# A change to a kernel

A Trainium2 kernel in raw Bass. Each change is traced through the code before it is run; then its result is given, and at the end why.

## The inputs

From the reference program:

~~~python
kernel_name = 'mk_decoder_postln_d1_seqx_r4_ec7d72'
~~~

The reference program's inputs, by name, type and shape:

~~~text
x: float32 [16, 256, 512]
ctx_2048: float32 [16, 256, 512]
L0_attn_Wq: float32 [512, 512]
L0_attn_bq: float32 [512]
L0_attn_Bq: float32 [16, 512]
L0_attn_Aq: float32 [512, 16]
L0_attn_Wk: float32 [512, 512]
L0_attn_bk: float32 [512]
L0_attn_Bk: float32 [16, 512]
L0_attn_Ak: float32 [512, 16]
L0_attn_Wv: float32 [512, 512]
L0_attn_bv: float32 [512]
L0_attn_Bv: float32 [16, 512]
L0_attn_Av: float32 [512, 16]
L0_attn_Wo: float32 [512, 512]
L0_attn_bo: float32 [512]
L0_attn_Bo: float32 [16, 512]
L0_attn_Ao: float32 [512, 16]
L0_xattn_Wq: float32 [256, 256]
L0_xattn_bq: float32 [256]
L0_xattn_Wk: float32 [256, 256]
L0_xattn_bk: float32 [256]
L0_xattn_Wv: float32 [256, 256]
L0_xattn_bv: float32 [256]
L0_xattn_Wo: float32 [256, 256]
L0_xattn_bo: float32 [256]
L0_ffn_w_gating: float32 [2, 512, 2048]
L0_ffn_w_linear: float32 [2048, 512]
~~~

## The kernel

This version passes the check below. Parts that the changes do not touch are left out, as marked.

~~~python
from contextlib import ExitStack
import concourse.bass as bass
from concourse import mybir
F32 = mybir.dt.float32
F32R = mybir.dt.float32r
BF16 = mybir.dt.bfloat16
FP8 = mybir.dt.float8e4
U16 = mybir.dt.uint16
U32 = mybir.dt.uint32
ALU = mybir.AluOpType
ACT = mybir.ActivationFunctionType
AX = mybir.AxisListType
P = 128
NB, L, D = 16, 256, 512
PAIRS = NB // 2
COLS = 2 * L
EPS = 1e-5
SH, SDH, RANK = 16, 32, 16
LORA_SCALE = 8.0 / RANK
S_SCALE = SDH ** -0.5
DC = D // P
SG = P // SDH
PROBS = 5
XH, XK = 16, 16
X_SCALE = XK ** -0.5
CC = L // P
XG = P // XK
TT = D // P
HID = 2048
HT = HID // P
QUARTERS = HID // D
# ... lines 32 to 36 left out
    def __init__(self, engine):
        self.engine, self.seen = engine, {}
    def wait_ge(self, sem, n):
        if n > self.seen.get(id(sem), 0):
            self.engine.wait_ge(sem, n)
            self.seen[id(sem)] = n
class Region:
    def __init__(self, nc, offset, size):
        self.nc, self.at, self.end = nc, offset, offset + size
    def sb(self, name, shape, dt):
        size = {F32: 4, F32R: 4, BF16: 2, FP8: 1}[dt]
        for n in shape[1:]:
            size *= n
        t = self.nc.alloc_sbuf_tensor_at(name, shape, dt, offset=self.at)
        self.at += -(-size // 32) * 32
        assert self.at <= self.end, (name, self.at, self.end)
        return t
class Sems:
    def __init__(self, nc, ctx, tag):
        self.nc, self.ctx, self.tag = nc, ctx, tag
    def sem(self, name):
        return self.ctx.enter_context(self.nc.semaphore(f"{self.tag}_{name}"))
def split3(pe, out, lhs, rhs, first, last):
    pe.matmul(out, lhs[0], rhs[0], start=first, stop=False)
    pe.matmul(out, lhs[1], rhs[0], start=False, stop=False)
    return pe.matmul(out, lhs[0], rhs[1], start=False, stop=last)
def self_attention_phase(nc, ctx, mem, banks, shared, a, x1_dram, f, wg_dram, wo_dram, sums_dram,
# ... lines 64 to 78 left out
    qst, kst = [[stacks[m] for stacks in (first, second, third)] for m in (0, 1)]
# ... lines 80 to 94 left out
    oc = r.sb("sa_oc", [P, 2, 2, L], F32)
    sm = r.sb("sa_sm", [P, 2, L], F32)
    inv = r.sb("sa_inv", [P, COLS], F32)
    den = r.sb("sa_den", [P, 2, L], F32)
# ... lines 99 to 104 left out
    mrow = r.sb("sa_mrow", [16, 2, P], F32R)
    sums = r.sb("sa_sums", [P, 16], F32)
# ... lines 107 to 111 left out
    U = PAIRS * SG
    S = 2 * SG
    STACK_AT = {"q": S, "k": S + 1}
    MAX_AT = 2 * S
    TURN_AT, EXP_AT = MAX_AT + SG, MAX_AT + S
    VALUES_AT = EXP_AT + SG + 1
    SUMS_AT = VALUES_AT + SG + 2
    LATE = 5
# ... lines 120 to 125 left out
    before = [max((m for m in range(n) if bank_of[m] == bank_of[n]), default=None)
              for n in range(len(order))]
# ... lines 128 to 130 left out
    m_at = {job: n for n, (_, _, job) in enumerate(sorted(m_order, key=lambda m: m[:2]))}
    SLOTS = range(S * (U + LATE + 2))
# ... lines 133 to 140 left out
    s_mb, s_mfree = s.sem("mb"), s.sem("mfree")
    s_row = [s.sem(f"row{n}") for n in range(2)]
    s_e, s_exp, s_av, s_od = s.sem("e"), s.sem("exp"), s.sem("av"), s.sem("od")
    s_sums, s_inv, s_back, s_den = s.sem("sums"), s.sem("inv"), s.sem("back"), s.sem("den")
# ... lines 145 to 155 left out
    def round_tile(slot, after):
        i, left = divmod(slot - after - S - 4, 5)
        return i if left == 0 and 0 <= i < len(f_tiles) else None
    def unit(slot, at_slot, steps=S):
        u, n = divmod(slot - at_slot, S)
        return (u, n) if 0 <= u < U and n < steps else None
    def rows_half(slot, at_slot):
        n, left = divmod(slot - at_slot, S * SG)
        return n if left == 0 and 0 <= n < PAIRS else None
    def split_chunks(slot, at_slots):
        p, left = divmod(slot + S, S * SG)
        return [(p, c) for c in range(DC) if at_slots[c] == left and 0 < p < PAIRS]
    def out_tiles(slot, after):
        u, step = divmod(slot - after, S)
        if LATE <= u < U and step >= 6:
            return [(u - LATE, 2 * step - 12), (u - LATE, 2 * step - 11)]
        if U <= u < U + LATE and step >= 4:
            return [(u - LATE, step - 4)]
        return []
    def left(wait, n):
        name, u, t = order[n]
        if name == "o":
            wait.wait_ge(s_added, 4 * u + t + 1)
        else:
            wait.wait_ge(s_copied, 3 * u + "vqk".index(name) + 1)
    def two(n):
        return slice(2 * (n % 4), 2 * (n % 4) + 2)
    def load_xraw(sp, wait, p):
        low_done(wait, p - 1, range(DC))
        sp.dma_start(xraw[:, :, :], a["xT"][p].rearrange("(c r) n -> r c n", r=P))\
          .then_inc(s_xraw, 16)
    def high_x(act, wait, p, c):
        wait.wait_ge(s_xraw, 16 * (p + 1))
        if c < DC - 1:
            wait.wait_ge(s_xfree, (DC - 1) * (p - 1) + c + 1)
        elif p:
            wait.wait_ge(s_pj, at["k", SG * p - 1, 0] + 1)
        act.activation(xh[:, c, :], xraw[:, c, :], ACT.Copy).then_inc(s_xh, 1)
    def low_x(engine, wait, p, c):
        wait.wait_ge(s_xh, DC * p + c + 1)
        engine.tensor_tensor(xl[:, c, :], xraw[:, c, :], xh[:, c, :].bitcast(F32),
                             ALU.subtract).then_inc(s_xl3 if c == 3 else s_xl, 1)
    def low_done(wait, p, chunks):
        for c in chunks:
            if c == 3:
                wait.wait_ge(s_xl3, p + 1)
            else:
                wait.wait_ge(s_xl, 3 * p + c + 1)
    def prelude():
        merge_lora(nc, s, a, names, wh, wl, [v[0], v[1], xnat[:, 0:4, :], prob_2k],
                   {"b": xnat[:, 0:4, :], "a": prob_2k}, {"b": qst[0], "a": kst[0]}, [*pj, mb[0]],
                   load_xraw, high_x, low_x)
    def sync(sp):
        wait = Waits(sp)
# ... lines 210 to 213 left out
        def stack(name, u):
            wait.wait_ge(s_pl, 2 * u + "qk".index(name) + 1)
            wait.wait_ge(s_e, S * (u - 2))
            wait.wait_ge(s_cst, 8)
            dst, parts = (qst, "hlh") if name == "q" else (kst, "hhl")
            for r, m in enumerate(parts):
                sp.dma_start(dst[u % 3][r * SDH:(r + 1) * SDH].bitcast(F32),
                             part[name + m][:, :].bitcast(F32)).then_inc(s_st[u % 3], 16)
        wait.wait_ge(s_cst, 8)
        for half in range(2):
            sp.dma_start(sums_dram[half], inv[1:9, :]).then_inc(s_zero, 16)
        sp.dma_start(ones_dram, kst[1][96:97].bitcast(F32)).then_inc(s_zero, 16)
        for slot in SLOTS:
# ... lines 227 to 254 left out
    def gpsimd(pool):
        wait = Waits(pool)
# ... lines 257 to 267 left out
        for slot in SLOTS:
# ... lines 269 to 279 left out
            if (un := unit(slot, SUMS_AT + 6, 1)):
                u = un[0]
                wait.wait_ge(s_den, u + 1)
                pool.tensor_tensor(oc[:, u % 2], oc[:, u % 2], den[:, :, :], ALU.mult).then_inc(s_norm, 1)
            if (un := unit(slot, SUMS_AT + 8, 1)):
                u = un[0]
# ... lines 286 to 317 left out
    def scalar(act):
        wait = Waits(act)
# ... lines 320 to 324 left out
        for slot in SLOTS:
# ... lines 326 to 333 left out
            if (un := unit(slot, TURN_AT + 1, 1)):
                u = un[0]
                wait.wait_ge(s_mfree, m_at[u, "turn"] + 1)
                act.dma_start(qst[u % 3][96:97].bitcast(F32).rearrange("p j n -> p (j n)"),
                              mrow[:, u % 2, :].bitcast(F32)).then_inc(s_row[u % 2], 16)
            if (un := unit(slot, SUMS_AT, 1)):
                u = un[0]
                wait.wait_ge(s_od, 2 * u + 2)
                wait.wait_ge(s_back, 16 * u)
                act.dma_start(sums[:, :], sm[0::SDH, :, :].rearrange("j b (s n) -> j (b s) n", n=16))\
                   .then_inc(s_sums, 16)
            if (un := unit(slot, SUMS_AT + 3, 1)):
                u = un[0]
                wait.wait_ge(s_inv, u + 1)
                wait.wait_ge(s_den, u)
                act.dma_start(inv[0::SDH, :].rearrange("j (s n) -> j s n", n=16), sums[:, :])\
                   .then_inc(s_back, 16)
            if (un := unit(slot, 2, 1)):
                u = un[0]
# ... lines 353 to 364 left out
            for b in range(2):
                if (un := unit(slot, VALUES_AT + SG * b + 1, 1)):
                    u = un[0]
                    wait.wait_ge(s_av, 2 * u + b + 1)
                    wait.wait_ge(s_ol, u - 1)
                    wait.wait_ge(s_sums, 16 * u)
                    act.activation(oc[:, u % 2, b, :], od[:, 0:L], ACT.Copy)
                    act.activation(sm[:, b, :], od[:, L:2 * L], ACT.Copy).then_inc(s_od, 1)
# ... lines 373 to 390 left out
    def tensor(pe):
        wait = Waits(pe)
        def bank_free(n):
            if before[n] is not None:
                left(wait, before[n])
# ... lines 396 to 412 left out
        def project_out(u, t):
            n, cols = at["o", u, t], slice(t * P, (t + 1) * P)
            wait.wait_ge(s_oh, u + 1)
            wait.wait_ge(s_ol, u + 1)
            bank_free(n)
            split3(pe, pj[bank_of[n]][:, :], [o[:, cols] for o in (oh, ol)],
                   [w["o"][:, u % SG, :] for w in (wh, wl)], True, True).then_inc(s_pj, 1)
        def values(u, b):
            wait.wait_ge(s_exp, S * u + SG * (b + 1))
            wait.wait_ge(s_od, 2 * u + b)
# ... lines 423 to 439 left out
        for slot in SLOTS:
# ... lines 441 to 444 left out
            if (un := unit(slot, EXP_AT)):
                u, n = un
                b, j, e = n // SG, n % SG, S * u + n
                q, k = qst[u % 3], kst[u % 3]
                wait.wait_ge(s_row[u % 2], 16 * (u // 2 + 1))
                wait.wait_ge(s_exp, e - 1)
                for t in range(2):
# ... lines 452 to 455 left out
            if (un := unit(slot, MAX_AT, SG)):
                u, step = un
                for n in (2 * step, 2 * step + 1):
                    b, j, m = n // SG, n % SG, m_at[u, n]
                    q, k = qst[u % 3], kst[u % 3]
                    wait.wait_ge(s_st[u % 3], 96 * (u // 3 + 1))
                    wait.wait_ge(s_mfree, m - 1)
                    for t in range(2):
                        last = pe.matmul(mb[m % 2][:, t * L:(t + 1) * L],
# ... lines 465 to 467 left out
            if (un := unit(slot, TURN_AT, 1)):
                u = un[0]
                m = m_at[u, "turn"]
                wait.wait_ge(s_cst, 8)
                wait.wait_ge(s_mfree, max(m - 1, m_at[u, S - 1] + 1))
                pe.transpose(mb[m % 2][0:16, 0:P], mneg[:, u % 2, :], ident[:, :]).then_inc(s_mb, 1)
            u, step = divmod(slot, S)
# ... lines 475 to 479 left out
    def vector(dve):
        wait = Waits(dve)
# ... lines 482 to 485 left out
        for slot in SLOTS:
            yield
            if (un := unit(slot, MAX_AT, SG)):
                u, step = un
                for n in (2 * step, 2 * step + 1):
                    b, j, m = n // SG, n % SG, m_at[u, n]
                    wait.wait_ge(s_mb, m + 1)
                    dve.tensor_reduce(mneg[:, u % 2, 4 * j + 2 * b:4 * j + 2 * b + 2],
                                      mb[m % 2][:, :].rearrange("p (t n) -> p t n", t=2),
                                      AX.X, ALU.max, negate=True).then_inc(s_mfree, 1)
            if (un := unit(slot, TURN_AT, 1)):
                u = un[0]
                m = m_at[u, "turn"]
                wait.wait_ge(s_mb, m + 1)
                wait.wait_ge(s_row[u % 2], 16 * (u // 2))
                dve.tensor_copy(mrow[:, u % 2, :], mb[m % 2][0:16, 0:P]).then_inc(s_mfree, 1)
            for w, t in out_tiles(slot, 1):
                m, n = 2 * (w // SG) + t // 2, at["o", w, t]
# ... lines 504 to 515 left out
            if (un := unit(slot, SUMS_AT + 2, 1)):
                u = un[0]
                wait.wait_ge(s_sums, 16 * (u + 1))
                dve.reciprocal(sums[:, :], sums[:, :]).then_inc(s_inv, 1)
            if (un := unit(slot, SUMS_AT + 5, 1)):
                u = un[0]
                wait.wait_ge(s_back, 16 * (u + 1))
                wait.wait_ge(s_norm, u)
                dve.stream_shuffle(den[:, :, :].rearrange("p b n -> p (b n)"), inv[:, :], [0] * SDH)\
                   .then_inc(s_den, 1)
            i = round_tile(slot, 3)
            if i is not None:
# ... lines 528 to 538 left out
    class Left:
        def projections(wait):
            wait.wait_ge(s_pj, last_qkv + 1)
        def parts(wait):
            wait.wait_ge(s_st[(U - 1) % 3], 96 * ((U - 1) // 3 + 1))
            wait.wait_ge(s_pl, 2 * U)
        def stacks(wait, n):
            wait.wait_ge(s_e, S * (max(range(n, U, 3)) + 1))
        def values(wait):
            wait.wait_ge(s_av, 2 * U)
        def output(wait):
            wait.wait_ge(s_pj, len(order))
        def rows(wait):
            for n in range(4):
                wait.wait_ge(s_out[n], 16 * len(range(n, 2 * PAIRS, 4)))
        def rounding(wait):
            wait.wait_ge(s_fout, 16 * len(f_tiles))
        def bank(wait, n):
            if n < 3:
                left(wait, last_of_bank[n])
            elif n == 7:
                wait.wait_ge(s_od, 2 * U)
            elif n < 5:
                wait.wait_ge(s_mfree, len(m_order))
            elif n < 7:
                wait.wait_ge(s_exp, S * U)
        def x1(wait, b):
            wait.wait_ge(s_out[b % 4], 16 * (b // 4 + 1))
        def rows_in_dram(wait):
            wait.wait_ge(s_zero, 48)
    return prelude, {"sync": sync, "gpsimd": gpsimd, "scalar": scalar, "tensor": tensor,
                     "vector": vector}, Left, len(SLOTS)
def merge_lora(nc, s, a, names, wh, wl, raw, lora_raw, lora, banks, load_xraw, high_x, low_x):
# ... lines 572 to 576 left out
    BLOCK = 32
    TO_POOL = (2, 3)
    def remainder(engine, which, n):
        rows = slice(low_block[which] * BLOCK, low_block[which] * BLOCK + RANK)
        part = lora[which][rows, n, :]
        engine.wait_ge(s_stack, 2 * n + 2)
        engine.tensor_tensor(part, lora_raw[which][rows, n, :], part.bitcast(F32), ALU.subtract)\
            .then_inc(s_rest[which], 1)
    def low(engine, n, c, sem):
        engine.wait_ge(s_high, DC * n + c + 1)
        engine.tensor_tensor(wl[names[n]][:, c, :], raw[n][:, c, :],
                             wh[names[n]][:, c, :].bitcast(F32), ALU.subtract).then_inc(sem, 1)
# ... lines 589 to 604 left out
        def _(pe):
            for n in range(4):
                pe.wait_ge(s_rest["b"], n + 1)
                pe.wait_ge(s_rest["a"], n + 1)
                for c in range(DC):
                    if n:
                        pe.wait_ge(s_sum, DC * (n - 1) + c + 1)
                    pe.matmul(banks[c][:, :], lora["b"][0:3 * BLOCK, n, c * P:(c + 1) * P],
                              lora["a"][0:3 * BLOCK, n, :], start=True, stop=True).then_inc(s_pr, 1)
# ... lines 614 to 629 left out
        def _(pool):
            pool.memset(lora_raw["a"][0:3 * BLOCK], 0.0).then_inc(s_zero, 1)
            for n in range(len(names)):
                remainder(pool, "a", n)
            pool.wait_ge(s_rest["a"], len(names))
            for n in range(len(names)):
                for c in TO_POOL:
                    low(pool, n, c, s_low["gpsimd"])
                if n == 0:
                    for c in range(DC):
                        low_x(pool, Waits(pool), 0, c)
# ... lines 641 to 654 left out
XROWS = 3 * XK
XTILES = XG * TT
XPROBS = 12, 16
SPREAD = D * 4 // P
def cross_attention_phase(nc, ctx, mem, banks, shared, left, a, x1_dram, x2_dram, inv_dram, ones_dram, wg_dram,
# ... lines 660 to 676 left out
    qst = [mem("weights").sb("xa_qst0", [P, XG // 2, D], F32R)]
# ... lines 678 to 681 left out
    parts, values, rounding = mem("parts"), mem("values"), mem("rounding")
# ... lines 683 to 685 left out
    oc = [rounding.sb(f"xa_oc{n}", [P, D], F32) for n in range(2)]
    den = [m.sb(f"xa_den{n}", [P, D], F32) for n, m in enumerate([rounding, values])]
# ... lines 688 to 696 left out
    mrow = r.sb("xa_mrow", [32, 2, P], F32R)
    sums = r.sb("xa_sums", [P, SPREAD], F32)
# ... lines 699 to 702 left out
    U = NB * 2
    S = XTILES
    STACK_AT = 20
    MAX_AT, TURN_AT, EXP_AT = S + 8, 2 * S + 10, 2 * S + 20
    BATCH = 2 * S
    GROUP = 4
    VALUES_AT = (EXP_AT + 9, EXP_AT + 12)
    OUT_AT = EXP_AT + 22
    ONES_AT = 82
    PRELUDE = 5
    LEAVES = {"q": 3, "k": 6, "v": 3, "o": 3}
# ... lines 714 to 724 left out
    jobs_in = {}
    for job in at:
# ... lines 727 to 729 left out
    m_at = {job: n for n, (_, _, job) in enumerate(sorted(m_order, key=lambda m: m[:2]))}
    def in_turn(count, few, more, begin):
        places = [few[n % len(few)] if n < begin else more[n % len(more)] for n in range(count)]
        before = [max((m for m in range(max(0, n - 2 * len(more)), n) if places[m] == places[n]), default=None)
                  for n in range(count)]
        return places, before
# ... lines 736 to 739 left out
    SLOTS = range(max(slot_of.values()) + 12)
# ... lines 741 to 749 left out
    s_st = [s.sem(f"stack{n}") for n in range(3)]
    s_mb, s_mfree = s.sem("mb"), s.sem("mfree")
    s_row = [s.sem(f"row{n}") for n in range(2)]
    s_e, s_exp, s_av = s.sem("e"), s.sem("exp"), s.sem("av")
    s_oc = [s.sem("oc0"), s.sem("oc1")]
    s_sums, s_inv, s_back = s.sem("sums"), s.sem("inv"), s.sem("back")
    s_den = [s.sem("den0"), s.sem("den1")]
    s_o, s_of, s_oh, s_ol = s.sem("o"), s.sem("of"), s.sem("oh"), s.sem("ol")
    s_bn, s_mv, s_ve, s_rstd, s_nm, s_y = (s.sem(n) for n in ["bn", "mv", "ve", "rstd", "nm", "y"])
    s_out = [s.sem(f"out{n}") for n in range(4)]
    def rows(dram, b):
        return dram[b * L:(b + 1) * L, :].rearrange("(c r) n -> r c n", r=P)
    def unit(slot, at_slot, steps=S):
        u, n = divmod(slot - at_slot, S)
        return (u, n) if 0 <= u < U and n < steps else None
    def output_half(slot, after):
        halves, left = divmod(slot - OUT_AT - after, S // 2)
        return divmod(halves, 2) if left == 0 and 0 <= halves < 2 * U else None
    def batch(slot, at_slot):
        b, left = divmod(slot - at_slot, BATCH)
        return b if left == 0 and 0 <= b < NB else None
    def one_rows(sp, n):
        for side in range(2):
            row = side * 64 + XROWS
            sp.dma_start(kst[n][row:row + 1].bitcast(F32), ones_dram).then_inc(s_krow[n], 16)
    def ones_of_values(dve, n):
        for half in range(2):
            dve.memset(v[n][:, :, half, :, (1 - half) * XK:(2 - half) * XK], 1.0).then_inc(s_ones[n], 1)
    def load_x(sp, wait, b):
        left.x1(wait, b)
        wait.wait_ge(s_out[b % 4], 32 * (b // 4))
        sp.dma_start(x1[b % 4][:, :, :], rows(x1_dram, b)).then_inc(s_x1[b % 4], 16)
    def load_c(sp, wait, b):
        wait.wait_ge(s_hi, 2 * b)
        wait.wait_ge(s_low, 2 * b)
        sp.dma_start(craw[:, :, :], rows(a["c"], b)).then_inc(s_c, 16)
    def high_x(act, wait, b):
        wait.wait_ge(s_x1[b % 4], 16 * (b // 4 + 1))
        if b:
            wait.wait_ge(s_pj, at["q", 2 * b - 1] + 1)
        act.activation(xh[:, :, :], x1[b % 4][:, :, :], ACT.Copy).then_inc(s_hi, 1)
    def high_c(act, wait, b):
        wait.wait_ge(s_c, 16 * (b + 1))
        if b:
            wait.wait_ge(s_pj, at["v", b - 1, 1] + 1)
        act.activation(ch[:, :, :], craw[:, :, :], ACT.Copy).then_inc(s_hi, 1)
    def low_x(engine, wait, b):
        wait.wait_ge(s_hi, 2 * b + 1)
        engine.tensor_tensor(xl[:, :, :], x1[b % 4][:, :, :], xh[:, :, :].bitcast(F32),
                             ALU.subtract).then_inc(s_low, 1)
    def low_c(engine, wait, b):
        wait.wait_ge(s_hi, 2 * b + 2)
        engine.tensor_tensor(cl[:, :, :], craw[:, :, :], ch[:, :, :].bitcast(F32),
                             ALU.subtract).then_inc(s_low, 1)
    def sync(sp):
        wait = Waits(sp)
        def load_w(n):
            sp.dma_start(wraw[n][:, :, :], a["W" + n].rearrange("(c r) n -> r c n", r=P))\
              .then_inc(s_w[n], 16)
        def stack(name, u):
            wait.wait_ge(s_pl, 2 * u + "qk".index(name) + 1)
            wait.wait_ge(s_e, S * (u - 2))
            if u == 0:
                wait.wait_ge(s_wl, len(names))
                wait.wait_ge(s_bo, 1)
            elif u < 3:
                left.stacks(wait, (2, 0)[u - 1])
            dst, order = (qst, (0, 1, 0)) if name == "q" else (kst, (0, 0, 1))
            for r, m in enumerate(order):
                for side in range(2):
                    row = side * 64 + r * XK
                    sp.dma_start(dst[u % 3][row:row + XK].bitcast(F32),
                                 part[name][side * 64:side * 64 + 64, m, :].bitcast(F32))\
                      .then_inc(s_st[u % 3], 16)
        yield
        for n in names:
            load_w(n)
        sp.dma_start(bqk[:, 0, :], a["bq"]).then_inc(s_bias, 16)
        sp.dma_start(bqk[:, 1, :], a["bk"]).then_inc(s_bias, 16)
        sp.dma_start(bo[:, :], a["bo"]).then_inc(s_bias, 16)
        sp.dma_start(bv[:, :], a["bv"]).then_inc(s_bias, 16)
        yield
        left.projections(wait)
        load_x(sp, wait, 0)
        load_c(sp, wait, 0)
        yield
        left.rows_in_dram(wait)
        one_rows(sp, 0)
        yield
        yield
        for slot in SLOTS:
            yield
            for n, stacks in ((1, 2), (2, 0)):
                if slot == S * n - 2:
                    left.stacks(wait, stacks)
                    one_rows(sp, n)
            if (un := unit(slot, TURN_AT + 1, 1)):
                u = un[0]
                wait.wait_ge(s_mfree, m_at[u, "turn"] + 1)
                for side in range(2):
                    row = side * 64 + XROWS
                    sp.dma_start(qst[u % 3][row:row + 1].bitcast(F32).rearrange("p j n -> p (j n)"),
                                 mrow[side * 16:side * 16 + 16, u % 2, :].bitcast(F32))\
                      .then_inc(s_row[u % 2], 16)
            if (un := output_half(slot, 1)):
                u, half = un
                wait.wait_ge(s_oc[half], u + 1)
                wait.wait_ge(s_back, 16 * (2 * u + half))
                sum_rows = oc[half][(1 - half) * XK::2 * XK, :].rearrange("j (s n) -> j s n", n=SPREAD)
                sp.dma_start(sums[:, :], sum_rows).then_inc(s_sums, 16)
            if (un := output_half(slot, 7)):
                u, half = un
                wait.wait_ge(s_inv, 2 * u + half + 1)
                wait.wait_ge(s_den[half], 16 * u)
                sp.dma_start(inv_dram[half][half::2, :].rearrange("j (s n) -> j s n", n=SPREAD),
                             sums[:, :]).then_inc(s_back, 16)
            if (un := output_half(slot, 11)):
                u, half = un
                wait.wait_ge(s_back, 16 * (2 * u + half + 1))
                wait.wait_ge(s_o, 2 * u + half - 1)
                (left.rounding, left.values)[half](wait)
                spread = inv_dram[half].rearrange("j (o n) -> j o n", o=1).broadcast_to([8, XK, D])
                sp.dma_start(den[half][:, :], spread).then_inc(s_den[half], 16)
            if (un := unit(slot, STACK_AT, 1)):
                stack("q", un[0])
            if (un := unit(slot, STACK_AT + 5, 1)):
                stack("k", un[0])
            if (b := batch(slot, -40)):
                load_c(sp, wait, b)
            if (b := batch(slot, -27)):
                load_x(sp, wait, b)
            for job in jobs_in.get(slot - 9, []):
                if job[0] == "o":
                    _, b, t = job
                    wait.wait_ge(s_y, CC * b + t + 1)
                    sp.dma_start(rows(x2_dram, b)[:, t, :], x1[b % 4][:, t, :]).then_inc(s_out[b % 4], 16)
            for q in range(2):
                if slot == BATCH * (4 + q):
                    left.rows(wait)
                    left.rounding(wait)
                    sp.dma_start(wg[q][:, :, :, :], wg_dram[q]).then_inc(s_wg[q], 16)
            if slot == BATCH * 6:
                wait.wait_ge(s_out[0], 32)
                wait.wait_ge(s_out[1], 32)
                left.output(wait)
                left.rows(wait)
                sp.dma_start(x2_first[:, :, :], x2_dram.rearrange("(p t r) n -> p r t n", t=4, r=P)[0])\
                  .then_inc(s_first, 16)
    def gpsimd(pool):
        wait = Waits(pool)
        yield
        yield
        left.projections(wait)
        yield
        low_x(pool, wait, 0)
        yield
        low_c(pool, wait, 0)
        yield
        for slot in SLOTS:
            yield
            for name in "qk":
                for job in jobs_in.get(slot - LEAVES[name] - 1, []):
                    if job[0] != name:
                        continue
                    u = job[1]
                    n = 2 * u + "qk".index(name)
                    wait.wait_ge(s_pjfree, at[job] + 1)
                    if u:
                        wait.wait_ge(s_st[(u - 1) % 3], 192 * ((u - 1) // 3 + 1))
                    pool.tensor_copy(part[name][:, 0, :], raw[name][:, :]).then_inc(s_ph, 1)
                    wait.wait_ge(s_ph, n + 1)
                    pool.tensor_tensor(part[name][:, 1, :], raw[name][:, :],
                                       part[name][:, 0, :].bitcast(F32), ALU.subtract).then_inc(s_pl, 1)
            if (un := output_half(slot, 16)):
                u, half = un
                wait.wait_ge(s_den[half], 16 * (u + 1))
                if half == 0:
                    wait.wait_ge(s_ol, u)
                left.parts(wait)
                pool.tensor_tensor((of, oc[1])[half][:, :], oc[half][:, :], den[half][:, :], ALU.mult)\
                    .then_inc(s_o, 1)
            if (un := unit(slot, OUT_AT + 34, 1)):
                u = un[0]
                wait.wait_ge(s_o, 2 * u + 2)
                pool.tensor_tensor(of[:, :], of[:, :], oc[1][:, :], ALU.add).then_inc(s_of, 1)
            if (un := unit(slot, OUT_AT + 37, 1)):
                u = un[0]
                wait.wait_ge(s_oh, u + 1)
                left.output(wait)
                pool.tensor_tensor(ol[:, u // 2 % 2, u % 2], of[:, :],
                                   oh[:, u // 2 % 2, u % 2].bitcast(F32), ALU.subtract)\
                    .then_inc(s_ol, 1)
            if (b := batch(slot, -13)):
                low_x(pool, wait, b)
            if (b := batch(slot, 1)):
                low_c(pool, wait, b)
            for job in jobs_in.get(slot - 5, []):
                if job[0] == "o":
                    _, b, t = job
                    n, one = CC * b + t, slice(t, t + 1)
                    wait.wait_ge(s_mv, n + 1)
# ... lines 951 to 961 left out
    def scalar(act):
        wait = Waits(act)
        def high_w(n):
            wait.wait_ge(s_w[n], 16)
            act.activation(wh[n][:, :, :], wraw[n][:, :, :], ACT.Copy).then_inc(s_wh, 1)
# ... lines 967 to 983 left out
        def columns(t):
            return t.rearrange("p (t f h d) -> p t f h d", t=2, f=2, d=XK)
        for slot in SLOTS:
            yield
            if (un := unit(slot, EXP_AT)):
# ... lines 989 to 993 left out
                elif place[e] < XPROBS[0]:
                    left.values(wait)
                else:
                    left.output(wait)
                act.activation(prob[place[e]][:, :], banks[eb[e]][:, :], ACT.Exp, scale=X_SCALE)\
                   .then_inc(s_exp, 1)
            if (un := output_half(slot, 0)):
                u, half = un
                wait.wait_ge(s_av, S // GROUP * u + 4 * half + 4)
                if half == 0:
                    wait.wait_ge(s_o, 2 * u - 1)
                else:
                    wait.wait_ge(s_of, u)
                left.rounding(wait)
                act.activation(oc[half][:, :], ob[:, :], ACT.Copy).then_inc(s_oc[half], 1)
            for job in [job for name in "qkv" for job in jobs_in.get(slot - LEAVES[name], []) if job[0] == name]:
                n = at[job]
                if job[0] in "qk":
# ... lines 1012 to 1017 left out
                elif job[0] == "v":
                    _, b, t = job
                    wait.wait_ge(s_av, S // GROUP * 2 * (b - 1))
                    if b % 2:
                        left.stacks(wait, 1)
                    else:
                        left.parts(wait)
                    wait.wait_ge(s_pj, n + 1)
                    for half in range(2):
                        last = act.activation(
                            v[b % 2][:, 2 * t:2 * t + 2, half, :, half * XK:(half + 1) * XK],
                            columns(pj[:, :])[:, :, half], ACT.Copy)
                    last.then_inc(s_pjfree, 1)
            if (un := unit(slot, OUT_AT + 35, 1)):
                u = un[0]
                wait.wait_ge(s_of, u + 1)
                left.stacks(wait, 1)
                if u >= 4:
                    wait.wait_ge(s_pj, at["o", u // 2 - 2, CC - 1] + 1)
                act.activation(oh[:, u // 2 % 2, u % 2], of[:, :], ACT.Copy).then_inc(s_oh, 1)
            for job in jobs_in.get(slot - 6, []):
                if job[0] == "o":
                    _, b, t = job
                    one, x = slice(t, t + 1), x1[b % 4][:, t, :]
                    wait.wait_ge(s_nm, CC * b + t + 1)
                    act.activation(x, x, ACT.Identity, bias=rstd[:, 2, one], scale=rstd[:, 1, one])\
                       .then_inc(s_y, 1)
            if (b := batch(slot, -14)):
                high_x(act, wait, b)
            if (b := batch(slot, 0)):
                high_c(act, wait, b)
    def tensor(pe):
        wait = Waits(pe)
        def project_part(job, i):
            name, n = job[0], at[job]
            if name in "qk":
                b, g = divmod(job[1], 2)
                terms = [(slice(0, D), i, [w[name][:, i, g * P:(g + 1) * P] for w in (wh, wl)],
                          [x[:, i, :] for x in ((xh, xl) if name == "q" else (ch, cl))])]
            elif name == "v":
                b, c0 = job[1], (2 * job[2] + i) * P
                terms = [(slice(i * L, (i + 1) * L), c, [x[:, c, c0:c0 + P] for x in (ch, cl)],
                          [w[name][:, c, :] for w in (wh, wl)]) for c in range(CC)]
            else:
                b, t = job[1], job[2]
                terms = [(slice(0, D), i, [w[name][:, i, t * P:(t + 1) * P] for w in (wh, wl)],
                          [o[:, b % 2, i, :] for o in (oh, ol)])]
            if name == "o":
                wait.wait_ge(s_oh, groups * b + i + 1)
                wait.wait_ge(s_ol, groups * b + i + 1)
            else:
                wait.wait_ge(s_hi, 2 * b + (1 if name == "q" else 2))
                wait.wait_ge(s_low, 2 * b + (1 if name == "q" else 2))
            if i == 0:
                wait.wait_ge(s_boe, CC)
# ... lines 1073 to 1078 left out
        def mb_free(m):
            if mb_before[m] is None:
                left.bank(wait, mb[m])
            else:
                wait.wait_ge(s_mfree, mb_before[m] + 1)
        def values(u, group):
            half, t = group // 4, group % 4
            wait.wait_ge(s_exp, S * u + GROUP * (group + 1))
            wait.wait_ge(s_pjfree, at["v", u // 2, 1] + 1)
            wait.wait_ge(s_ones[u // 2 % 2], 2)
            if t == 0:
                wait.wait_ge(s_oc[1 - half], u + half)
                left.bank(wait, 7)
            for j in range(4):
# ... lines 1093 to 1110 left out
        for slot in SLOTS:
            yield
            if (un := unit(slot, EXP_AT)):
                u, n = un
                e, t = S * u + n, n // 4 % 4
                head = 4 * (n // 16) + n % 4
                rows_of = slice(head % 2 * 64, head % 2 * 64 + XROWS + 1)
                wait.wait_ge(s_wl, 4)
                wait.wait_ge(s_row[u % 2], 32 * (u // 2 + 1))
                wait.wait_ge(s_krow[u % 3], 32)
                if eb_before[e] is None:
                    left.bank(wait, eb[e])
                else:
                    wait.wait_ge(s_exp, eb_before[e] + 1)
                pe.matmul(banks[eb[e]][:, :], kst[u % 3][rows_of, head // 2, t * P:(t + 1) * P],
                          qst[u % 3][rows_of, head // 2, :], start=True, stop=True).then_inc(s_e, 1)
            if (un := unit(slot, MAX_AT)):
                u, n = un
                m, t = m_at[un], n // 2 % TT
                rows_of = slice((n + 1) % 2 * 64, (n + 1) % 2 * 64 + XROWS)
                wait.wait_ge(s_st[u % 3], 192 * (u // 3 + 1))
                mb_free(m)
                pe.matmul(banks[mb[m]][:, :], qst[u % 3][rows_of, n // 8, t * P:(t + 1) * P],
                          kst[u % 3][rows_of, n // 8, :], start=True, stop=True).then_inc(s_mb, 1)
            for odd in range(2):
                if (un := unit(slot, VALUES_AT[odd])) and un[1] % (2 * GROUP) == 0:
                    values(un[0], un[1] // GROUP + odd)
            if (un := unit(slot, TURN_AT, 1)):
                u = un[0]
                m = m_at[u, "turn"]
                mb_free(m)
                wait.wait_ge(s_mfree, m_at[u, S - 1] + 1)
                pe.transpose(banks[mb[m]][0:32, 0:P], mneg[:, u % 2, :], ident[:, :]).then_inc(s_mb, 1)
            for job in jobs_in.get(slot, []):
                for i in range(2):
                    project_part(job, i)
    def vector(dve):
        wait = Waits(dve)
        def low_w(n):
            wait.wait_ge(s_wh, names.index(n) + 1)
            dve.tensor_tensor(wl[n][:, :, :], wraw[n][:, :, :], wh[n][:, :, :].bitcast(F32),
                              ALU.subtract).then_inc(s_wl, 1)
# ... lines 1153 to 1157 left out
        for slot in SLOTS:
            yield
            if (un := unit(slot, MAX_AT)):
                u, n = un
                m = m_at[un]
                wait.wait_ge(s_mb, m + 1)
                column = (n + 1) % 2 * 16 + n // 8 * 4 + n // 2 % TT
                dve.tensor_reduce(mneg[:, u % 2, column:column + 1], banks[mb[m]][:, :], AX.X, ALU.max,
                                  negate=True).then_inc(s_mfree, 1)
            if slot == 20:
                left.parts(wait)
                ones_of_values(dve, 0)
            if slot == ONES_AT:
                left.stacks(wait, 1)
                ones_of_values(dve, 1)
            if (un := unit(slot, TURN_AT, 1)):
                u = un[0]
                m = m_at[u, "turn"]
                wait.wait_ge(s_mb, m + 1)
                wait.wait_ge(s_row[u % 2], 32 * (u // 2))
                dve.tensor_copy(mrow[:, u % 2, :], banks[mb[m]][0:32, 0:P]).then_inc(s_mfree, 1)
            for job in jobs_in.get(slot - LEAVES["o"], []):
                if job[0] == "o":
                    n = at[job]
                    _, b, t = job
                    x = x1[b % 4]
                    wait.wait_ge(s_boe, CC)
                    wait.wait_ge(s_pj, n + 1)
                    dve.scalar_tensor_tensor(x[:, t, :], pj[:, :], bo[:, t:t + 1],
                                             x[:, t, :], ALU.add, ALU.add).then_inc(s_pjfree, 1)
                    wait.wait_ge(s_pjfree, n + 1)
                    dve.bn_stats(stats[:, t, :], x[:, t, :]).then_inc(s_bn, 1)
                    wait.wait_ge(s_bn, CC * b + t + 1)
                    wait.wait_ge(s_nm, CC * b + t - 1)
                    dve.bn_aggr(mv[:, t, :], stats[:, t, :]).then_inc(s_mv, 1)
            if (un := output_half(slot, 6)):
                k = 2 * un[0] + un[1]
                wait.wait_ge(s_sums, 16 * (k + 1))
                dve.reciprocal(sums[:, :], sums[:, :]).then_inc(s_inv, 1)
    class Left:
        def projections(wait):
            wait.wait_ge(s_pj, max(at["q", U - 1], at["k", U - 1], at["v", NB - 1, 1]) + 1)
        def parts(wait):
            wait.wait_ge(s_st[(U - 1) % 3], 192 * ((U - 1) // 3 + 1))
            wait.wait_ge(s_pl, 2 * U)
        def stacks(wait, n):
            wait.wait_ge(s_e, S * (max(range(n, U, 3)) + 1))
        def values(wait, n):
            wait.wait_ge(s_av, S // GROUP * 2 * (max(range(n, NB, 2)) + 1))
        def probabilities(wait):
            wait.wait_ge(s_av, S // GROUP * U)
        def bank(wait, n):
            if n == 2:
                wait.wait_ge(s_pjfree, len(at))
            elif n in mb:
                wait.wait_ge(s_mfree, len(m_order))
            elif n == 7:
                wait.wait_ge(s_oc[0], U)
                wait.wait_ge(s_oc[1], U)
            else:
                wait.wait_ge(s_exp, S * U)
        def x2(wait, b):
            wait.wait_ge(s_out[b % 4], 32 * (b // 4 + 1))
    return {"sync": sync, "gpsimd": gpsimd, "scalar": scalar, "tensor": tensor, "vector": vector}, \
        Left, PRELUDE + len(SLOTS)
def ffn_phase(nc, ctx, mem, banks, shared, left, wg_dram, wo_dram, x2_dram, wg, s_wg, x2_first, s_first, out):
# ... lines 1224 to 1236 left out
    mag = mem("output_rest").sb("ff_mag", [P, 4, COLS], BF16)
    xq = [mem(where).sb(f"ff_xq{n}", [P, DC, COLS], BF16) for n, where in enumerate(["sums_rest", "values"])]
    total = mem("weights").sb("ff_total", [P, 4, COLS], F32)
    r = mem("ffn_small")
# ... lines 1241 to 1245 left out
    PRELUDE = 7
# ... lines 1247 to 1255 left out
    def rows(dram, p):
        return dram.rearrange("(p t r) n -> p r t n", t=4, r=P)[p]
    def sync(sp):
        wait = Waits(sp)
        def load(p):
            wait.wait_ge(s_out[p % 3], 16 * (p // 3))
            for b in (2 * p, 2 * p + 1):
                left.x2(wait, b)
            sp.dma_start(x2[p % 3][:, :, :], rows(x2_dram, p)).then_inc(s_x2[p % 3], 16)
# ... lines 1265 to 1275 left out
        for p in range(PAIRS):
            if p < PAIRS - 1:
                wait.wait_ge(s_y, 4 * p + 4)
                sp.dma_start(rows(out, p), x2[p % 3][:, :, :]).then_inc(s_out[p % 3], 16)
            else:
                for t in range(4):
                    wait.wait_ge(s_y, 4 * p + t + 1)
# ... lines 1283 to 1286 left out
        for n in range(3):
            stores = [4 if p == PAIRS - 1 else 1 for p in range(n, PAIRS, 3)]
            wait.wait_ge(s_out[n], 16 * sum(stores))
    def gpsimd(pool):
        wait = Waits(pool)
# ... lines 1292 to 1312 left out
    def scalar(act):
        wait = Waits(act)
        def round_x(p, c):
            n = DC * p + c
            wait.wait_ge(s_tb, n + 1)
            wait.wait_ge(s_xq, n - 1)
            act.activation(x8[:, c % 2, :], tb[c % 2][:, :], ACT.Copy, saturate=False)\
               .then_inc(s_x8, 1)
            wait.wait_ge(s_x8, n + 1)
            if p >= 2 and c == 0:
                wait.wait_ge(s_ub, HT * (p - 1))
            if p == 1 and c == 0:
                left.probabilities(wait)
            act.activation(xq[p % 2][:, c, :], x8[:, c % 2, :], ACT.Copy).then_inc(s_xq, 1)
        yield
        yield
        for c in range(DC):
            yield
            if c == 0:
                left.values(wait, 0)
            round_x(0, c)
        yield
# ... lines 1335 to 1347 left out
        wait = Waits(pe)
        def turn_x(p, c):
            wait.wait_ge(s_x2[p % 3], 16 * (p // 3 + 1))
            wait.wait_ge(s_x8, DC * p + c - 1)
            for t in range(4):
                last = pe.transpose(tb[c % 2][:, t * P:(t + 1) * P],
                                    x2[p % 3][:, t, c * P:(c + 1) * P], ident[:, :])
            last.then_inc(s_tb, 1)
        def down(p, t):
            n = 4 * p + t
            wait.wait_ge(s_wo, 16)
            wait.wait_ge(s_hq, HT * (p + 1))
            wait.wait_ge(s_sum, n - 1)
            if n < 2:
                left.bank(wait, (7, 2)[n])
            for h in range(HT):
                last = pe.matmul(lb[n % 2][:, :], hq[p % 2][:, h, t * P:(t + 1) * P],
                                 wo[:, h, :], start=(h == 0), stop=(h == HT - 1))
            last.then_inc(s_lb, 1)
# ... lines 1367 to 1395 left out
    def vector(dve):
        wait = Waits(dve)
# ... lines 1398 to 1410 left out
        def round_product(n):
            if n % HT == 0 and n >= 2 * HT:
                wait.wait_ge(s_lb, 4 * (n // HT - 1))
            wait.wait_ge(s_hs, n + 1)
            dve.tensor_tensor(hq[n // HT % 2][:, n % HT, :], total[:, n % 4, :], mag[:, n % 4, :],
                              ALU.subtract).then_inc(s_hq, 1)
        def normalise(m):
            t, x = m % 4, x2[m // 4 % 3][:, m % 4, :]
            wait.wait_ge(s_rstd, m + 1)
            dve.tensor_scalar(x, x, mv[:, t, 0:1], rstd[:, 1, t:t + 1], ALU.subtract, ALU.mult)\
               .then_inc(s_y, 1)
        for _ in range(PRELUDE):
            yield
        for n in (0, 1):
            left.stacks(wait, n)
        left.values(wait, 0)
        left.parts(wait)
        LAG = 2
# ... lines 1429 to 1454 left out
def _dram(nc, arrays, name, array):
    arrays[name] = array
    return nc.dram_tensor(name, array.shape, mybir.dt.from_np(array.dtype), kind="ExternalInput").ap()
def kernel(**inputs):
# ... lines 1459 to 1464 left out
    def give(name, array):
        return _dram(nc, arrays, name, np.ascontiguousarray(array))
    def rows_by_group(t, heads):
        g = P // (t.shape[-1] // heads)
        v = t.reshape(*t.shape[:-1], heads // g, g, -1)
        return np.swapaxes(v, -1, -2).reshape(t.shape)
    def rows_by_side(t):
        v = t.reshape(-1, XH // XG, XG // 2, 2, XK)
        return v.transpose(0, 1, 3, 4, 2).reshape(t.shape)
    def by_partition(t):
        return t.reshape(-1, P).T
# ... lines 1476 to 1502 left out
    out = nc.dram_tensor("out", (NB * L, D), F32, kind="ExternalOutput").ap()
# ... lines 1504 to 1507 left out
CROSS_AT, CROSS_PRELUDE, CROSS_SLOTS_AT, TAIL_AT = 253, 5, 260, 281
FFN_AT = [1022, 1046, 1070, 1078, 1086, 1094, 1108]
def turns_of_phases(steps):
    turns = []
    for slot in range(steps[0]):
        turns.append(0)
        if CROSS_AT <= slot < CROSS_AT + CROSS_PRELUDE:
            turns.append(1)
        elif slot >= CROSS_SLOTS_AT:
            turns += [1] * (4 if slot < TAIL_AT else 3)
    for slot in range(turns.count(1) - CROSS_PRELUDE, steps[1] - CROSS_PRELUDE):
        beside = slot in FFN_AT or (slot > FFN_AT[-1] and (slot - FFN_AT[-1]) % 2 == 0)
        turns += [1] + [2] * beside
    return turns + [2] * (steps[2] - turns.count(2))
def build(nc, a, x, f, out):
    def scratch(name, shape, dt):
        return nc.dram_tensor(name, shape, dt, kind="Internal").ap()
# ... lines 1525 to 1539 left out
    def mem(name):
        return Region(nc, *stretches[name])
    with ExitStack() as ctx:
        ctx.enter_context(nc.sbuf_tensor("arena", [P, (start - 1152) // 4], F32))
        banks = [ctx.enter_context(nc.psum_tensor(f"bank{n}", [P, 512], F32)) for n in range(8)]
# ... lines 1545 to 1548 left out
        x2_first = mem("sums").sb("x2_first", [P, 4, D], F32)
        s = Sems(nc, ctx, "next")
        s_wg, s_first = [s.sem(f"wg{q}") for q in range(QUARTERS)], s.sem("x2_first")
        prelude, first, left, slots = self_attention_phase(
            nc, ctx, mem, banks, shared, a, x1, f, wg_rounded, wo_rounded, inv, one_row)
        then, left, more = cross_attention_phase(
            nc, ctx, mem, banks, shared, left, x, x1, x2, inv, one_row, wg_rounded, wg, s_wg, x2_first, s_first)
# ... lines 1556 to 1558 left out
        def program(name, engine):
            phases = [p[name](engine) for p in (first, then, last)]
            for p in phases:
                next(p)
            for turn in turns:
                next(phases[turn], None)
# ... lines 1565 to 1567 left out
            def _(sp):
                program("sync", sp)
            @block.gpsimd
            def _(pool):
                program("gpsimd", pool)
            @block.scalar
            def _(act):
                program("scalar", act)
            @block.tensor
            def _(pe):
                program("tensor", pe)
            @block.vector
            def _(dve):
                program("vector", dve)
~~~

## The check

Each version is built for the chip and then run in the instruction-level simulator with its race detector on. The run must end, and the outputs must be finite and agree with the reference within bounds. A version can fail by a data race, a semaphore race, a deadlock, NaN or inf, wrong values, a read of memory that it has not written, or a refusal by the build. The simulator fills memory that was never written with NaN and refuses most reads of bytes that still belong to an earlier tile.

## Change 1, to the kernel above

~~~diff
--- before.py
+++ after.py
@@ -843,42 +843,15 @@
                 if slot == S * n - 2:
                     left.stacks(wait, stacks)
                     one_rows(sp, n)
-            if (un := unit(slot, TURN_AT + 1, 1)):
-                u = un[0]
-                wait.wait_ge(s_mfree, m_at[u, "turn"] + 1)
-                for side in range(2):
-                    row = side * 64 + XROWS
-                    sp.dma_start(qst[u % 3][row:row + 1].bitcast(F32).rearrange("p j n -> p (j n)"),
-                                 mrow[side * 16:side * 16 + 16, u % 2, :].bitcast(F32))\
-                      .then_inc(s_row[u % 2], 16)
-            if (un := output_half(slot, 1)):
-                u, half = un
-                wait.wait_ge(s_oc[half], u + 1)
-                wait.wait_ge(s_back, 16 * (2 * u + half))
-                sum_rows = oc[half][(1 - half) * XK::2 * XK, :].rearrange("j (s n) -> j s n", n=SPREAD)
-                sp.dma_start(sums[:, :], sum_rows).then_inc(s_sums, 16)
-            if (un := output_half(slot, 7)):
-                u, half = un
-                wait.wait_ge(s_inv, 2 * u + half + 1)
-                wait.wait_ge(s_den[half], 16 * u)
-                sp.dma_start(inv_dram[half][half::2, :].rearrange("j (s n) -> j s n", n=SPREAD),
-                             sums[:, :]).then_inc(s_back, 16)
-            if (un := output_half(slot, 11)):
-                u, half = un
-                wait.wait_ge(s_back, 16 * (2 * u + half + 1))
-                wait.wait_ge(s_o, 2 * u + half - 1)
-                (left.rounding, left.values)[half](wait)
-                spread = inv_dram[half].rearrange("j (o n) -> j o n", o=1).broadcast_to([8, XK, D])
-                sp.dma_start(den[half][:, :], spread).then_inc(s_den[half], 16)
             if (un := unit(slot, STACK_AT, 1)):
                 stack("q", un[0])
             if (un := unit(slot, STACK_AT + 5, 1)):
                 stack("k", un[0])
-            if (b := batch(slot, -40)):
+            if (b := batch(slot, -28)):
                 load_c(sp, wait, b)
-            if (b := batch(slot, -27)):
+            if (b := batch(slot, -24)):
                 load_x(sp, wait, b)
-            for job in jobs_in.get(slot - 9, []):
+            for job in jobs_in.get(slot - 14, []):
                 if job[0] == "o":
                     _, b, t = job
                     wait.wait_ge(s_y, CC * b + t + 1)
@@ -920,7 +893,7 @@
                     wait.wait_ge(s_ph, n + 1)
                     pool.tensor_tensor(part[name][:, 1, :], raw[name][:, :],
                                        part[name][:, 0, :].bitcast(F32), ALU.subtract).then_inc(s_pl, 1)
-            if (un := output_half(slot, 16)):
+            if (un := output_half(slot, 17)):
                 u, half = un
                 wait.wait_ge(s_den[half], 16 * (u + 1))
                 if half == 0:
@@ -1042,6 +1015,33 @@
                     wait.wait_ge(s_nm, CC * b + t + 1)
                     act.activation(x, x, ACT.Identity, bias=rstd[:, 2, one], scale=rstd[:, 1, one])\
                        .then_inc(s_y, 1)
+            if (un := unit(slot, TURN_AT + 2, 1)):
+                u = un[0]
+                wait.wait_ge(s_mfree, m_at[u, "turn"] + 1)
+                for side in range(2):
+                    row = side * 64 + XROWS
+                    act.dma_start(qst[u % 3][row:row + 1].bitcast(F32).rearrange("p j n -> p (j n)"),
+                                 mrow[side * 16:side * 16 + 16, u % 2, :].bitcast(F32))\
+                      .then_inc(s_row[u % 2], 16)
+            if (un := output_half(slot, 1)):
+                u, half = un
+                wait.wait_ge(s_oc[half], u + 1)
+                wait.wait_ge(s_back, 16 * (2 * u + half))
+                sum_rows = oc[half][(1 - half) * XK::2 * XK, :].rearrange("j (s n) -> j s n", n=SPREAD)
+                act.dma_start(sums[:, :], sum_rows).then_inc(s_sums, 16)
+            if (un := output_half(slot, 9)):
+                u, half = un
+                wait.wait_ge(s_inv, 2 * u + half + 1)
+                wait.wait_ge(s_den[half], 16 * u)
+                act.dma_start(inv_dram[half][half::2, :].rearrange("j (s n) -> j s n", n=SPREAD),
+                             sums[:, :]).then_inc(s_back, 16)
+            if (un := output_half(slot, 13)):
+                u, half = un
+                wait.wait_ge(s_back, 16 * (2 * u + half + 1))
+                wait.wait_ge(s_o, 2 * u + half - 1)
+                (left.rounding, left.values)[half](wait)
+                spread = inv_dram[half].rearrange("j (o n) -> j o n", o=1).broadcast_to([8, XK, D])
+                act.dma_start(den[half][:, :], spread).then_inc(s_den[half], 16)
             if (b := batch(slot, -14)):
                 high_x(act, wait, b)
             if (b := batch(slot, 0)):
@@ -1190,7 +1190,7 @@
                     wait.wait_ge(s_bn, CC * b + t + 1)
                     wait.wait_ge(s_nm, CC * b + t - 1)
                     dve.bn_aggr(mv[:, t, :], stats[:, t, :]).then_inc(s_mv, 1)
-            if (un := output_half(slot, 6)):
+            if (un := output_half(slot, 7)):
                 k = 2 * un[0] + un[1]
                 wait.wait_ge(s_sums, 16 * (k + 1))
                 dve.reciprocal(sums[:, :], sums[:, :]).then_inc(s_inv, 1)
~~~

### Trace

**Step 1. The hunks, in order.**
- Cross-attention `sync`: five DMAs leave SP: the `mrow` to `qst` row pair (`s_row`), `oc` to `sums` (`s_sums`), `sums` to `inv_dram` (`s_back`), and the spread of `inv_dram` to `den` (`s_den`).
- Same function: `load_c` goes from offset -40 to -28, and `load_x` from -27 to -24.
- Same function: the x2 store moves from `jobs_in.get(slot - 9)` to `slot - 14`. It touches `x1[b % 4]`, `x2_dram` and `s_out[b % 4]`.
- `gpsimd`: the multiply by `den` goes from 16 to 17 (`s_o`).
- `scalar`: the removed DMAs reappear on ACT. The row DMA is at TURN_AT + 2, and the others at 1, 9 and 13.
- `vector`: the reciprocal goes from 6 to 7 (`s_inv`).

**Step 2. Constants.** XG = 128/16 = 8 and TT = 4, so S = 32. U = 32, MAX_AT = 40, TURN_AT = 74, EXP_AT = 84, OUT_AT = 106. A half begins at B = 106 + 32u + 16·half.

**Step 3. The row DMA on ACT.** For u=0 it is in slot 76, u=15 in 556, u=31 in 1068. It waits `s_mfree` for the turn, which DVE raises in slots 74, 554, 1066. PE needs `s_row` at EXP_AT, slots 84, 564, 1076, so the order by slots holds. Is the old row of `qst[u % 3]` still being read by unit u-3? SP's `wait.wait_ge(s_e, S * (u - 2))` in `stack` no longer precedes this DMA on its own queue. The chain still exists: that wait, the stack DMAs, PE's `wait.wait_ge(s_st[u % 3], 192 * (u // 3 + 1))`, the max matmuls, DVE's reductions, PE's wait on `m_at[u, S - 1] + 1`, the transpose, the copy to `mrow`, `s_mfree`. For u=3 it demands `s_e` ≥ 32, all of unit 0. It is closed by the `s_st` wait. `mrow` is protected by `wait.wait_ge(s_row[u % 2], 32 * (u // 2))`.

**Step 4. The sums chain for one half.** ACT copies `oc` at B, issues `sums` at B+1, DVE inverts at B+7, ACT writes `inv_dram` at B+9, ACT spreads at B+13, and Pool multiplies at B+17.
- u=0, half 0: slots 106, 107, 113, 115, 119, 123.
- u=15, half 0: 586, 587, 593, 595, 599, 603.
- u=31, half 1: 1114, 1115, 1121, 1123, 1127, 1131.

Each DMA waits on its producer's full count: `s_oc`, `s_inv`, `s_back`. The Trainium skill's DMA page says two DMAs on one queue are not ordered, so the wait `16 * (2 * u + half + 1)` before the spread matters, and it is kept. The overwrite of `sums` waits `s_back` at 16·k, so only one DMA of that stream is in flight. The operands are plain fp32 copies with no cast, and the same skill page counts ACT as an HWDGE issuer, so the engine is legal.

**Step 5. Does `inv_dram` still follow the zero writes of the first phase?** Those raise `s_zero`, and only SP calls `left.rows_in_dram(wait)`. SP does so before it issues the stack DMAs. From those, `s_st`, the max matmuls, the turn, `s_row`, `s_e`, `s_exp`, `s_av` and ACT's copy lead to `s_oc` and this DMA. The order is carried transitively, so this place holds.

**Step 6. Can ACT now wait on itself?** At B+13 it waits `s_o` ≥ 2u + half - 1, the multiply of the previous unit's same half, at B-15. For u=1, half 0 that is count 1, raised in slot 123, while the wait is in slot 151. At OUT_AT+34 Pool's add needs `s_o` = 2u+2; half 1's multiply is now at OUT_AT+33, one slot earlier. ACT's `oh` copy at +35 and Pool's `ol` at +37 follow. ACT's next copy at B(u,1) needs `s_of` ≥ u; the add of u-1 is in slot 108 + 32u, before 122 + 32u. `left.values` asks for the first phase's `s_av`. Cross slot 135 falls near first-phase slot 298, and the last value matmuls of the first phase come near 281. No cycle appears here.

**Step 7. The load offsets.** For b=1, `load_c` moves from slot 24 to 36, and `high_c` waits for it in slot 64. `load_x` moves from 37 to 40, with `high_x` in slot 50. For b=15 the numbers are 932 against 960 and 936 against 946. Does `load_x(b)` precede the store it waits for? It waits `s_out[b % 4]` ≥ 32·(b//4), the stores of batch b-4. SP reaches those only if their job slot plus 14 is below 64b - 24. `ol` of unit 2(b-4)+1 is issued at 64b - 81, so 42 slots remain after it. The exact "o" slots are in left-out lines, so the margin is not settled but looks ample.

**Step 8. The store offset at the end of the loop.** The loop runs over `SLOTS = range(max(slot_of.values()) + 12)`, and no hunk changes it. Let M be that maximum. The last slot is M + 11. The consumers of an "o" job sit at +3 (DVE), +5 (Pool), +6 (ACT) and formerly +9 (SP), all inside M + 11. The store is now at +14. A job in slot M would be stored in slot M + 14, which SP never reaches.

Is the job in slot M the last "o" job? The construction of `slot_of` is left out. Its name and the consumers suggest it maps jobs to slots. By the dependencies, `("o", 15, 1)` needs `s_ol` ≥ 32, which Pool issues in slot 106 + 37 + 992 = 1135. The last max is in slot 1063, the last exp in 1107, and the last q, k and v work precedes those. Nothing else printed competes with the last "o" job. The old lag 9 against 12 fits that reading. A job at M - 3 or earlier would still be stored, so at least the final tile is lost.

**Step 9. What waits for the lost store?** Batch 15 uses `s_out[3]`. Batches 3, 7, 11 and 15 have two stores each, 8 × 16 = 128. Without the last there are at most 112. The FFN's SP `load(p)` for p=7 calls `left.x2(wait, 15)`, which is `wait.wait_ge(s_out[b % 4], 32 * (b // 4 + 1))` with 32 × 4 = 128. No later instruction raises it: the cross generator has ended, and `next(phases[turn], None)` adds nothing. SP stops at this wait, `s_x2[1]` lacks its last increment, PE's `turn_x(7, 0)` waits for 16·3 = 48, and the output of pair 7 never leaves.

**Step 10. Could wrong values or a race be met before it?** The wait stands before the load of x2, so the unwritten `x2_dram` rows are not read. The `x1` buffer of batch 15 has no later writer in this phase. The other moved DMAs keep their waits.

**Step 11. Weighing.** The move to ACT seems ordered throughout; its riskiest write, `inv_dram` after the zeroing, is covered through SP's program order. The store lag of 14 against a tail of 12 slots drops the final x2 store on every schedule, if the last "o" job is the maximum of `slot_of`, as the dependencies indicate. The forecast is that the FFN's last x2 load waits for 128 on a semaphore that stays at 112 or less, and the run does not end.

Verdict before the run: it deadlocks (chance of passing: 5 in 100).

### Result

The version deadlocked.

~~~text
DeadlockException: Deadlock detected!
simulate(): machine quiescent with 5 timeline(s) still parked — deadlock:
  Core 0: SP is stuck at I-1625 (DMACopy, kernel.py:1264): xa_out3 (Sem215) is 112 and must be >= 128. Everything found on this core that adds to it has run; SP I-1595 (DMACopy, kernel.py:858) is the last in program order.
  Core 0: ACT is stuck at I-9083 (EventSemaphore, just before kernel.py:1319): ff_tb (Sem219) is 28 and must be >= 29. PE I-21910 (Matmult, kernel.py:1353) would add 1, but comes 4 instructions after I-21906, where PE is stuck; 3 more instructions would add to it.
  Core 0: PE is stuck at I-21906 (EventSemaphore, just before kernel.py:1353): ff_x21 (Sem217) is 32 and must be >= 48. SP I-1625 (DMACopy, kernel.py:1264) would add 16, but SP is stuck at it.
  Core 0: DVE is stuck at I-27718 (EventSemaphore, just before kernel.py:1402): ff_gelu (Sem224) is 104 and must be >= 105. ACT I-9090 (Activation, kernel.py:1343) would add 1, but comes 5 instructions after I-9083, where ACT is stuck; 23 more instructions would add to it.
  Core 0: PL is stuck at I-3655 (EventSemaphore, just before kernel.py:1302): ff_hm (Sem227) is 104 and must be >= 105. DVE I-27724 (TensorScalarPtr, kernel.py:1409) would add 1, but comes 4 instructions after I-27718, where DVE is stuck; 23 more instructions would add to it.
~~~

## Trying a fix

Steps 8 and 9 found this: SP's wait for `xa_out3`, 112 against 128, lacks the store lost at lag 14. The repair can fit every store into the 12-slot tail; 11 does, while a longer tail would put more FFN turns ahead of the store.

~~~diff
--- before.py
+++ after.py
@@ -852,5 +852,5 @@
             if (b := batch(slot, -24)):
                 load_x(sp, wait, b)
-            for job in jobs_in.get(slot - 14, []):
+            for job in jobs_in.get(slot - 11, []):
                 if job[0] == "o":
                     _, b, t = job
~~~

A job in slot M, the largest in `slot_of`, is now stored in slot M + 11, the last one, so batch 15 brings `xa_out3` to 128. The lag still exceeds the old 9, and ACT's `s_y` comes at 6. The risk is an FFN turn of SP falling between M + 9 and M + 11 in left-out lines, or a late race that the deadlock hid; the moved DMAs keep their waits, so a pass is likely. Chance of passing: 84 in 100.

The patched version passed the check.

The run confirms that with lag 11 every x2 store is issued inside the unchanged loop and that the phases then end. It cures the fault and gives up three of the five slots by which the change had delayed that store. It does not test the reason given against a longer tail: `turns_of_phases` shows that more FFN turns would come first, but whether SP would then wait too early rests on left-out FFN lines. The patched version was not run on a chip.

## Why change 1 failed

The deciding rule comes from the code: a stage with lag k over `SLOTS = range(max(slot_of.values()) + 12)` is sure to be reached for every job only if k is at most 11. Before the change, a lag of 9 kept the store inside that tail.

A chip would be harmed too, because no instruction remains that would raise `xa_out3` past 112; the Trainium skill on debugging hangs lists unsatisfiable semaphore waits as a cause.

The trace in hindsight. Step 8 decided it by setting the lag against the tail, and step 9 followed the loss to the wait that the message prints.

Step 8 rested on the left-out construction of `slot_of`, taking the last "o" job as its maximum or within two slots of it. The result settles that one store of batch 15 is missing. The margin in step 7 also rested on left-out "o" slots; the failing run bears it out, since SP passed every `load_x`, the last in slot 936, with the store at lag 14, and stopped only at the FFN's load. The DMAs moved to ACT, cleared in steps 3 to 6, stand unchanged in the patched version, so the simulator found no fault there.

To carry over. When a stage of a slot-scheduled loop is given a larger lag, compare that lag with the slots the loop runs past its last job, and count the increments that the next phase waits for.
